# Causal latent attention with rotary keys, LoRA experts and a gated output

A Trainium2 kernel in raw Bass, and a series of changes to it. Each change is traced through the code, then its result is given.

`prepare` normalises the input tiles, computes the latent, rotary and routed LoRA projections, and stores keys, values, a linear branch and turned queries in DRAM. `attend` sweeps 16 units, each a couple of 256 queries with 8 heads, over its key tiles: one CORNER and one LATE pair on the diagonal, then FULL pairs below it. For each half of a pair the tensor engine writes `score_ps`, the scalar engine takes the exponential, the vector engine clips it, the two engines sum and split it, and the tensor engine accumulates weighted values in `out_ps`. FULL pairs use 64-row tiles in a straight part and a crossed part that swap PSUM banks, ordered by `score_straight` and `weigh_straight`. `combine` merges the output weights, scales and projects the heads and applies a sigmoid gate; counted semaphores order all engines and DMAs.

## The inputs

The reference program's inputs, by name, type and shape:

~~~text
L0_attn_x: float32 [1, 2048, 512]
L0_attn_W_DQ: float32 [128, 512]
L0_attn_W_UQ: float32 [2048, 128]
L0_attn_W_QR: float32 [1024, 128]
L0_attn_W_DKV: float32 [128, 512]
L0_attn_W_UK: float32 [2048, 128]
L0_attn_W_UV: float32 [2048, 128]
L0_attn_W_KR: float32 [64, 512]
L0_attn_W_O: float32 [512, 2048]
L0_ffn_weight: float32 [512, 512]
L0_ffn_lora_A: float32 [8, 16, 512]
L0_ffn_lora_B: float32 [8, 512, 16]
L0_ffn_router_w: float32 [8, 512]
~~~

## The kernel

This version passes the check below. Parts that the changes do not touch are left out, as marked.

~~~python
from contextlib import ExitStack
import concourse.bass as bass
from concourse import mybir
from concourse.alu_op_type import AluOpType as ALU
ACT = mybir.ActivationFunctionType
AX = mybir.AxisListType
F32 = mybir.dt.float32
F32R = mybir.dt.float32r
P = 128
SEQ = 2048
DIM = 512
KC = DIM // P
TILES = SEQ // P
HEADS = 16
LAT = 128
ROT = 64
HALF = ROT // 2
EXPERTS, RANK = 8, 16
ER = EXPERTS * RANK
LORA_SCALE = 32.0 / RANK
EPS = 1e-5
QK_SCALE = (P + ROT) ** -0.5
CLIP = 80.0
P_MAX = 2.718281828459045 ** (CLIP * QK_SCALE)
P_MIN = 2.718281828459045 ** (-CLIP * QK_SCALE)
GROUP = 4
GROUPS = TILES // GROUP
GT = GROUP * P
C_BASE = 0
C_A = DIM
C_ROUTER = C_A + ER
C_KV = C_ROUTER + EXPERTS
C_Q = C_KV + LAT
C_KR = C_Q + LAT
C_ALL = C_KR + 2 * ROT
SMALL = C_Q - C_A
COUPLES = TILES // 2
CT = 2 * P
UNITS = 2 * COUPLES
UHEADS = HEADS // 2
HQ = UHEADS * CT
HW = HQ // 2
HH = UHEADS // 2
SK = 4 * P
SV = 2 * P
def since(eng, sem, count):
    if not isinstance(count, int) or count > 0:
        eng.wait_ge(sem, count)
def raw(ap):
    return ap.bitcast(F32)
class Persistent:
    def __init__(self, nc, ctx):
        def sb(name, shape, dt):
            return ctx.enter_context(nc.sbuf_tensor(name, shape, dt))
# ... lines 55 to 64 left out
class Top:
    def __init__(self, nc, ctx):
        self.head_rows = ctx.enter_context(nc.sbuf_tensor("head_rows", [P, HQ], F32, side="right"))
        self.sums = ctx.enter_context(nc.sbuf_tensor("sums", [P, 512], F32, side="right"))
        with ExitStack() as lent:
            self.q_h, self.q_l, self.rot_hh, self.rot_l0 = (
                lent.enter_context(nc.sbuf_tensor(name, [P, HQ], F32R, side="right"))
                for name in ("q_h0", "q_l0", "rot_hh0", "rot_l0"))
            self.total = lent.enter_context(nc.sbuf_tensor("total0", [P, HQ], F32, side="right"))
        self.wo = ctx.enter_context(nc.sbuf_tensor("wo", [P, HEADS, DIM], F32, side="right"))
        self.uv = ctx.enter_context(nc.sbuf_tensor("uv", [P, HEADS, LAT], F32, side="right"))
def prepare(nc, keep, x, w_all, w_uq, w_uk, w_qr, lora_b, cos, sin, keys, values, linear, turned_out):
    ctx = ExitStack()
    with ctx:
        def sb(name, shape, dt=F32):
            return ctx.enter_context(nc.sbuf_tensor(name, shape, dt))
        def ps(name, shape):
            return ctx.enter_context(nc.psum_tensor(name, shape, F32))
        def sem(name):
            return ctx.enter_context(nc.semaphore(name))
# ... lines 85 to 93 left out
        b_l = sb("b_l", [P, DIM], F32R)
        xt_h = sb("xt_h", [P, KC, GT], F32R)
        xt_l = sb("xt_l", [P, KC, GT], F32R)
        key_out = sb("key_out", [P, GROUP, 3 * P], F32R)
        value_out = sb("value_out", [P, GROUP, SV], F32R)
        small = sb("small", [P, GROUP, ER + EXPERTS])
        turn_h = sb("turn_h", [P, GROUP, P], F32R)
        turn_l = sb("turn_l", [P, GROUP, P], F32R)
        weighted = sb("weighted", [P, GROUP, ER])
        rot_a = sb("rot_a", [P, GT])
        rot_b = sb("rot_b", [P, GT])
        ident = sb("ident", [P, P])
        prod = [[w_stage[:, 2 * n + m // 2, (m % 2) * 512:(m % 2 + 1) * 512] for m in range(4)] for n in range(2)]
        rot_f = [x_all[:, 8 + 2 * n:10 + 2 * n, :] for n in range(2)]
        rot_hl = [x_all[:, 4 * n:4 * n + 4, :].bitcast(F32R).rearrange("p (w e) n -> p w e n", w=2) for n in range(2)]
        stats = sb("stats", [P, GROUP, 6])
        moments = sb("moments", [P, GROUP, 2])
        deviation = sb("deviation", [P, GROUP])
        rstd = sb("rstd", [P, GROUP])
        eps = sb("eps", [P, 1])
        warm = sb("warm", [P, 1])
        order = sb("order", [P, EXPERTS])
        r1 = sb("r1", [P, GROUP])
        rt = [sb(f"rt{n}", [P, GROUP, EXPERTS]) for n in range(5)]
        rw = sb("rw", [P, GROUP, EXPERTS])
        base_ps = ps("base_ps", [P, GROUP, DIM])
        turn_ps = ps("turn_ps", [P, 2, 512])
        work_ps = ps("work_ps", [P, 2, 512])
        x_first = [sem(f"x_first{a}") for a in range(GROUP)]
        x_next, x_late = sem("x_next"), sem("x_late")
        w_in = [sem(f"w_in{c}") for c in range(KC)]
        uqk_in, rest_in, qr_in = sem("uqk_in"), sem("rest_in"), sem("qr_in")
        constants = sem("constants")
        cleared = sem("cleared")
        absorbed = sem("absorbed")
        absorb_high = sem("absorb_high")
        absorb_split = sem("absorb_split")
        w_high, w_low = sem("w_high"), sem("w_low")
        rest_high, rest_low = sem("rest_high"), sem("rest_low")
        stats_done, var_done = sem("stats_done"), sem("var_done")
        dev_done, rstd_done = sem("dev_done"), sem("rstd_done")
        norm_done = sem("norm_done")
        lora_turned = sem("lora_turned")
        lora_high = sem("lora_high")
# ... lines 138 to 161 left out
        WORK = GROUP + 3
        ROUTER = 15
        ROPE = 5
        KEY_STORES = 9
        block = ctx.enter_context(nc.Block())
        @block.sync
        def _(sp):
            def load_x(g, signal):
                sp.dma_start(x_all[:, g * GROUP:(g + 1) * GROUP, :],
                             x[g * GT:(g + 1) * GT, :].rearrange("(a p) n -> p a n", p=P)).then_inc(signal, 16)
            for a in range(GROUP):
                sp.dma_start(x_all[:, a, :], x[a * P:(a + 1) * P, :]).then_inc(x_first[a], 16)
            for c in range(KC):
                sp.dma_start(w_stage[:, c, :], w_all[c * P:(c + 1) * P, :]).then_inc(w_in[c], 16)
            sp.dma_start(uq, w_uq).then_inc(uqk_in, 16)
            sp.dma_start(uk, w_uk).then_inc(uqk_in, 16)
            load_x(1, x_next)
            sp.dma_start(b_stage[:, :], lora_b).then_inc(rest_in, 16)
            sp.dma_start(keep.cos[:, 0:SEQ], cos).then_inc(rest_in, 16)
            sp.dma_start(keep.sin[:, 0:SEQ], sin).then_inc(rest_in, 16)
            sp.dma_start(qr_stage[:, :], w_qr).then_inc(qr_in, 16)
            sp.wait_ge(absorbed, 2)
            load_x(2, x_late)
            sp.wait_ge(x_late, 16)
            load_x(3, x_late)
            def store_rows(g):
                sp.wait_ge(work_used, WORK * g + GROUP)
                sp.dma_start(values[bass.ds(g * GROUP, GROUP), :, :].rearrange("a p n -> p a n"),
                             raw(value_out[:, :, :])).then_inc(values_out, 16)
                sp.wait_ge(rope_s, ROPE * (g + 1))
                out = keys[bass.ds(g * GROUP, GROUP), :, :]
                sp.dma_start(out[:, :, 0:2 * P].rearrange("a p n -> p a n"),
                             raw(key_out[:, :, 0:2 * P])).then_inc(keys_out, 16)
                for n in range(4):
                    for block in (2, 3):
                        to = (n // 2) ^ (block - 2)
                        rows = out[:, to * ROT:(to + 1) * ROT, block * P:(block + 1) * P].rearrange("a (f e) n -> e f a n", e=2)
                        sp.dma_start(rows[n % 2], raw(key_out[n * HALF:(n + 1) * HALF, :, 2 * P:3 * P])).then_inc(keys_out, 16)
            with sp.Fori(0, GROUPS - 1) as g:
                store_rows(g)
                sp.wait_ge(y_done, GROUP * (g + 1))
                sp.dma_start(linear[bass.ds(g * GROUP, GROUP), :, :].rearrange("a p n -> p a n"),
                             y[:, :, :]).then_inc(y_out, 16)
            store_rows(GROUPS - 1)
            for n in range(2):
                sp.wait_ge(r_low, n + 1)
                sp.dma_start(turned_out[n].rearrange("w p n -> p w n"),
                             raw(rot_hl[n]).rearrange("p w e n -> p w (e n)")).then_inc(turned_stored, 16)
            for a in range(GROUP):
                t = (GROUPS - 1) * GROUP + a
                sp.wait_ge(y_done, t + 1)
                sp.dma_start(linear[t], y[:, a, :]).then_inc(y_out, 16)
            sp.wait_ge(turned_stored, 32)
            sp.wait_ge(keys_out, 16 * KEY_STORES * GROUPS)
            sp.wait_ge(values_out, 16 * GROUPS)
            sp.wait_ge(y_out, 16 * (GROUPS - 1 + GROUP))
        @block.gpsimd
        def _(pool):
            nc.gpsimd.memset(ident[:, :], 0.0).then_inc(cleared, 1)
            nc.gpsimd.memset(keep.causal[:, :], P_MAX).then_inc(cleared, 1)
            nc.gpsimd.memset(eps[:, :], EPS).then_inc(constants, 1)
            for e in range(EXPERTS):
                nc.gpsimd.memset(order[:, e:e + 1], float(EXPERTS - e)).then_inc(constants, 1)
            for t in (keep.cos, keep.sin, raw(keep.cq_h[:, :]), raw(keep.cq_l[:, :])):
                nc.gpsimd.memset(t[:, SEQ:SEQ + CT], 0.0).then_inc(constants, 1)
            pool.wait_ge(cleared, 2)
            nc.gpsimd.affine_select(out=ident[:, :], in_=ident[:, :], compare_op=ALU.not_equal, fill=1.0,
                                    base=0, pattern=[[-1, P]], channel_multiplier=1).then_inc(constants, 1)
            nc.gpsimd.affine_select(out=keep.causal[:, :], in_=keep.causal[:, :], compare_op=ALU.is_ge, fill=0.0,
                                    base=0, pattern=[[1, CT]], channel_multiplier=-1).then_inc(constants, 1)
            nc.gpsimd.memset(keep.ones[:, :], 1.0).then_inc(constants, 1)
        CONSTANTS = 1 + EXPERTS + 4 + 3
        @block.tensor
        def _(pe):
# ... lines 236 to 251 left out
            def rotary(n, banks):
# ... lines 253 to 257 left out
                mm.then_inc(r_scored, 1)
            def group(g, first=False, last=False):
                for a in range(GROUP):
                    pe.wait_ge(turn_used, GROUP * g + a + 1)
# ... lines 262 to 311 left out
                for a in range(GROUP):
                    pe.matmul(base_ps[:, a, :], turn_h[:, a, :], b_h[:, :], start=False, stop=False)
                    pe.matmul(base_ps[:, a, :], turn_l[:, a, :], b_h[:, :], start=False, stop=False)
                    pe.matmul(base_ps[:, a, :], turn_h[:, a, :], b_l[:, :], start=False,
                              stop=True).then_inc(linear_done, 1)
                if not last:
                    for a in range(2, GROUP):
# ... lines 319 to 324 left out
        def _(act):
# ... lines 326 to 337 left out
            def turn_x(a, n):
                act.wait_ge(turned, n + a + 1)
                nc.scalar.copy(xt_h[:, :, a * P:(a + 1) * P],
                               turn_ps[:, a % 2, :].rearrange("p (c t) -> p c t", c=KC)).then_inc(turn_high, 1)
            for a in range(GROUP):
                if a < KC - 1:
                    w_high_part(a + 1)
                turn_x(a, 0)
            def group(g, first=False, last=False):
                since(act, values_out, 16 * g)
                for a in range(GROUP):
# ... lines 349 to 389 left out
        def _(dve):
            tiles_seen = dve.alloc_register("tiles_seen")
            dve.reg_mov(tiles_seen, GROUP)
            def statistics(g, first=False):
                for a in range(GROUP):
                    if first:
                        dve.wait_ge(x_first[a], 16)
                    t = bass.ds(g * GROUP + a, 1)
                    nc.vector.bn_stats(stats[:, a, :], x_all[:, t, :].rearrange("p a n -> p (a n)")).then_inc(stats_done, 1)
                dve.wait_ge(stats_done, tiles_seen)
                dve.reg_add(tiles_seen, tiles_seen, GROUP)
# ... lines 401 to 403 left out
            def inverses(g):
                dve.wait_ge(dev_done, g + 1)
                nc.vector.reciprocal(rstd[:, :], deviation[:, :]).then_inc(rstd_done, 1)
                dve.wait_ge(rstd_done, g + 1)
            def normalise(g, a):
                t = g * GROUP + a
                nc.vector.tensor_scalar(xn[:, a, :], x_all[:, bass.ds(t, 1), :].rearrange("p a n -> p (a n)"),
                                        moments[:, a, 0:1], rstd[:, a:a + 1],
                                        ALU.subtract, ALU.mult).then_inc(norm_done, 1)
            def turn_x(a, n):
                dve.wait_ge(turn_high, n + a + 1)
# ... lines 415 to 429 left out
            dve.wait_ge(constants, CONSTANTS)
            def group(g, first=False, last=False):
                for a in range(GROUP):
                    dve.wait_ge(work_high, (WORK - 1) * g + a + 1)
# ... lines 434 to 468 left out
                nc.vector.scalar_tensor_tensor(out=rw[:, :, :], in0=rest[:, :, :], scalar=LORA_SCALE, in1=most,
                                               op0=ALU.mult, op1=ALU.mult).then_inc(shares_done, 1)
                dve.wait_ge(shares_done, g + 1)
                nc.vector.tensor_tensor(
                    weighted[:, :, :].rearrange("p a (e r) -> p (a e) r", r=RANK),
                    small[:, :, 0:ER].rearrange("p a (e r) -> p a e r", r=RANK),
                    rw[:, :, :].rearrange("p a e -> p (a e)").unsqueeze(2).to_broadcast([P, GROUP * EXPERTS, RANK]),
                    ALU.mult).then_inc(weighted_done, 1)
                assert step[0] == ROUTER
                if first:
# ... lines 479 to 489 left out
                nc.vector.tensor_tensor(rot_a[0:ROT, :], work_ps[0:ROT, 0, :], keep.cos[0:ROT, bass.ds(g * GT, GT)],
                                        ALU.mult).then_inc(rope_s, 1)
                nc.vector.tensor_tensor(rot_b[0:ROT, :], work_ps[ROT:P, 0, :], keep.sin[ROT:P, bass.ds(g * GT, GT)],
                                        ALU.mult).then_inc(work_used, 1)
                dve.wait_ge(work_used, WORK * (g + 1))
                nc.vector.tensor_tensor(rot_a[0:HALF, :], rot_a[0:HALF, :], rot_b[0:HALF, :],
# ... lines 496 to 531 left out
            def turn_queries(n, banks):
# ... lines 533 to 535 left out
                for out, rows, angle in zip(prod[n], (even, odd, even, odd), (cos, sin, sin, cos)):
                    nc.vector.tensor_tensor(out.rearrange("p (g t) -> p g t", g=2), rows, angle, ALU.mult).then_inc(r_read, 1)
            def add_queries(n):
                dve.wait_ge(r_read, 4 * n + 4)
# ... lines 540 to 549 left out
FULL, CORNER, LATE = range(3)
class Unit:
    def __init__(self, couple, par, added):
        self.couple, self.par = couple, par
        self.added = added
# ... lines 555 to 559 left out
def sweep(eng, pair):
    def two(t, unit, k, prev):
        pair(t, unit, k, 0, FULL, prev)
        pair(t + 1, unit, k + 1, 1, FULL, FULL)
    def units(m, before, added, prev):
        for par in range(2):
            unit = Unit(m, par, added + par * (4 * m + 2))
# ... lines 567 to 587 left out
PAIRS = 2 * COUPLES * (COUPLES + 1)
EARLY = UNITS - 2
SPREADS = 4
def attend(nc, keep, top, keys, values, turned, w_uv, w_o, heads_out, sums_out, inverses):
    ctx = ExitStack()
    with ctx:
        def sb(name, shape, dt=F32):
            return ctx.enter_context(nc.sbuf_tensor(name, shape, dt))
        def sem(name):
            return ctx.enter_context(nc.semaphore(name))
# ... lines 598 to 606 left out
        total = [top.total, sb("total1", [P, HQ])]
        head_rows, sums = top.head_rows, top.sums
        prod = [sb(f"prod{n}", [P, 512]) for n in range(4)]
        rot_f = sb("rot_f", [P, 2, 512])
        rot_hl = sb("rot_hl", [P, 2, 2, 512], F32R)
        early_sums = sb("early_sums", [EARLY * UHEADS, CT])
        score_ps = ctx.enter_context(nc.psum_tensor("score_ps", [P, 2, HW], F32))
        out_ps = ctx.enter_context(nc.psum_tensor("out_ps", [P, 4, 512], F32))
        zeroed = sem("zeroed")
        keys_in, values_in = sem("keys_in"), sem("values_in")
        scored = sem("scored")
        exp_done = sem("exp_done")
        clipped = sem("clipped")
        high_done = sem("high_done")
        begun = sem("begun")
        summed = sem("summed")
        split = sem("split")
        weighed = sem("weighed")
        out_read = sem("out_read")
        score_straight, weigh_straight = sem("score_straight"), sem("weigh_straight")
        q_scored = sem("q_scored")
        q_high = sem("q_high")
        q_split = sem("q_split")
        r_scored = sem("r_scored")
        r_read = sem("r_read")
# ... lines 632 to 654 left out
        def _(sp):
            loads_before = sp.alloc_register("loads_before")
            def pair(t, unit, k, slot, kind, prev):
                loaded = 16 * t
                if not isinstance(t, int):
                    sp.reg_mov(loads_before, loaded)
                    loaded = sp.snap(loads_before, min_val=0, max_val=16 * PAIRS)
                since(sp, scored, 2 * (t - 1))
                since(sp, keys_in, loaded)
                sp.dma_start(raw(key_slot[slot][:, :]), one_of(keys, k)).then_inc(keys_in, 16)
                since(sp, weighed, 2 * (t - 1))
                since(sp, values_in, loaded)
                sp.dma_start(raw(value_slot[slot][:, :]), one_of(values, k)).then_inc(values_in, 16)
            sweep(sp, pair)
            sp.wait_ge(heads_stored, 16 * (UNITS - 1))
            sp.wait_ge(sums_stored, 16 * (UNITS - 1))
            sp.wait_ge(weights_in, 32)
            sp.wait_ge(inverses_out, 16)
        @block.gpsimd
        def _(pool):
            for n in range(2):
                for c in range(2):
                    rest = slice((1 - c) * ROT, (2 - c) * ROT)
                    nc.gpsimd.memset(chunks(raw(rot_l0[n][rest, :]))[:, :, c, :], 0.0).then_inc(zeroed, 1)
            def store(n):
                pool.wait_ge(out_read, 2 * n + 2)
                pool.dma_start(one_of(heads_out, n), head_rows[:, :]).then_inc(heads_stored, 16)
                pool.wait_ge(sums_read, n + 1)
                pool.dma_start(one_of(sums_out, n).rearrange("(q g) t -> q (g t)", g=2),
                               sums[0:P:32, :]).then_inc(sums_stored, 16)
            queries = pool.alloc_register("queries")
            pool.reg_mov(queries, 3)
            def during(n, par, first=False, has_next=True, has_second=True):
                if has_next:
                    since(pool, passed, 16 * n)
                    pool.wait_ge(q_scored, queries)
                    pool.reg_add(queries, queries, 2)
                    gather(pool, n + 1, 1 - par, scattered)
                if not first:
                    store(n - 1)
                if has_second:
                    pool.wait_ge(r_step, 4 * n + 4)
                    pool.dma_start(turned[bass.ds(n + 2, 1), :, :, :].rearrange("a w p n -> p (a w) n"),
                                   raw(rot_hl[:, :, :, :]).rearrange("p w e n -> p w (e n)")).then_inc(passed, 16)
            during(0, 0, first=True)
            during(1, 1)
            with pool.Fori(1, COUPLES - 1) as m:
                for par in range(2):
                    during(2 * m + par, par)
            during(UNITS - 2, 0, has_second=False)
            pool.wait_ge(sums_stored, 16 * EARLY)
            pool.dma_start(early_sums[:, :], sums_out[0:EARLY].rearrange("u h t -> (u h) t")).then_inc(early_in, 16)
            pool.wait_ge(scored, 2 * (PAIRS - 2 * COUPLES) + 1)
            pool.dma_start(top.wo[:, :, :], w_o).then_inc(weights_in, 16)
            during(UNITS - 1, 1, has_next=False, has_second=False)
            pool.wait_ge(summed_up, UNITS - 1)
            pool.dma_start(top.uv[:, :, :], w_uv.rearrange("p (h l) -> p h l", h=HEADS)).then_inc(weights_in, 16)
            pool.wait_ge(inverted, 1)
            pool.dma_start(inverses[0:EARLY].rearrange("u h t -> (u h) t"), early_sums[:, :]).then_inc(inverses_out, 16)
        @block.tensor
        def _(pe):
            def latent(couple, heads, half):
                tokens = bass.ds(couple * CT, CT)
                for h in range(HH):
# ... lines 719 to 723 left out
                mm.then_inc(q_scored, 1)
            def rotary(couple, heads):
                tokens = bass.ds(couple * CT, CT)
                for n in range(4):
# ... lines 728 to 733 left out
            def sum_up(par, bank):
# ... lines 735 to 737 left out
                mm.then_inc(summed_up, 1)
            def scores(half, par, slot, kind):
                key_high, key_low, *key_rot = (key_slot[slot][:, n * P:(n + 1) * P] for n in range(4))
                def columns(buffer, c):
# ... lines 742 to 745 left out
                for c in range(1 if kind == LATE else 2):
# ... lines 747 to 751 left out
                    if kind == LATE:
                        mm.then_inc(score_straight, 1)
                    if kind == LATE:
                        lows = columns(rot_l0[par], c)
                        for n in range(2):
                            mm = pe.matmul(out[:, n * CT:(n + 1) * CT].rearrange("p (h t) -> p h t", t=P), key_rot[n],
                                           lows[:, 2 * n:2 * n + 2, :], start=False, stop=n == 1)
                    else:
                        mm = pe.matmul(out, key_rot[c], columns(rot_l0[par], c), start=False, stop=True)
                mm.then_inc(scored, 1)
            ROWS = (slice(0, ROT), slice(ROT, P))
            def half_scores(full, half, par, slot, crossed):
                if crossed:
                    pe.wait_ge(score_straight, full + half + 1)
                key_high, key_low, *key_rot = (key_slot[slot][:, n * P:(n + 1) * P] for n in range(4))
                blocks = [(key_high, key_high, q_h), (key_high, key_high, q_l), (key_low, key_low, q_h)]
                if crossed:
                    blocks.append((key_rot[1], key_rot[0], rot_hh))
                else:
                    blocks += [(key_rot[0], key_rot[1], rot_hh), (key_rot[0], key_rot[1], rot_l0)]
                for n, (upper, lower, moving) in enumerate(blocks):
                    for r, keys_of in enumerate((upper, lower)):
                        c = 1 - r if crossed else r
                        mm = pe.matmul(score_ps[:, half, c * 512:(c + 1) * 512], keys_of[ROWS[r], :],
                                       moving[par][ROWS[r], half * HW + c * 512:half * HW + (c + 1) * 512],
                                       start=n == 0 and not crossed, stop=n == len(blocks) - 1 and crossed)
                mm.then_inc(scored if crossed else score_straight, 1)
            def half_weigh(full, t, half, slot, kind, crossed):
                if crossed:
                    pe.wait_ge(weigh_straight, full + half + 1)
                else:
                    pe.wait_ge(values_in, 16 * (t + 1))
                    pe.wait_ge(split, 2 * t + half + 1)
                    pe.wait_ge(weighed, 2 * t + half - 1)
                high, low = value_slot[slot][:, 0:P], value_slot[slot][:, P:SV]
                for n, (values_of, weights) in enumerate(((high, prob_h), (high, prob_l), (low, prob_h))):
                    for r in range(2):
                        c = 1 - r if crossed else r
                        out = out_ps[:, 2 * half + c, :]
                        moving = weights[half][ROWS[r], c * 512:(c + 1) * 512]
                        if kind == LATE:
                            out = out.rearrange("p (h t) -> p h t", t=CT)[:, :, P:CT]
                            moving = weights[half][ROWS[r], c * CT:(c + 1) * CT].rearrange("p (h t) -> p h t", t=P)
                        mm = pe.matmul(out, values_of[ROWS[r], :], moving, start=False, stop=False)
                mm.then_inc(weighed if crossed else weigh_straight, 1)
            def weigh(t, half, slot, kind, last, turned_before=None):
                pe.wait_ge(split, 2 * t + half + 1)
                high, low = value_slot[slot][:, 0:P], value_slot[slot][:, P:SV]
                first = kind == CORNER
                for c in range(2):
                    if turned_before is not None:
                        pe.wait_ge(r_read, 4 * turned_before + 2 * c + 2)
                    out = out_ps[:, 2 * half + c, :]
                    cols = slice(c * 512, (c + 1) * 512)
                    p_h, p_l = prob_h[half][:, cols], prob_l[half][:, cols]
                    if kind == LATE:
                        out = out.rearrange("p (h t) -> p h t", t=CT)[:, :, P:CT]
                        cols = slice(c * 256, (c + 1) * 256)
                        p_h, p_l = (p[half][:, cols].rearrange("p (h t) -> p h t", t=P) for p in (prob_h, prob_l))
                    pe.matmul(out, high, p_h, start=first, stop=False)
                    mm = pe.matmul(out, high, p_l, start=False, stop=False)
                    if c == 0 and first:
                        mm.then_inc(weigh_straight, 1)
                    mm = pe.matmul(out, low, p_h, start=False, stop=last)
                mm.then_inc(weighed, 1)
            def pair(t, unit, k, slot, kind, prev):
                n, par = unit.n, unit.par
                pe.wait_ge(keys_in, 16 * (t + 1))
                if kind == FULL:
                    full = unit.added + 2 * k + 2
                    for half in range(2):
                        since(pe, exp_done, 2 * t - 1 + half)
                        for crossed in (False, True):
                            half_scores(full, half, par, slot, crossed)
                            half_weigh(full, t - 1, half, 1 - slot, prev, crossed)
                    return
                if kind == CORNER:
                    pe.wait_ge(q_split, 2 * n + 2)
                    pe.wait_ge(first_scattered, 16 * SPREADS)
                    since(pe, scattered, 16 * SPREADS * n)
                if kind == LATE and unit.has_next:
                    pe.wait_ge(q_split, 2 * n + 3)
                since(pe, exp_done, 2 * t - 1)
                scores(0, par, slot, kind)
                if prev in (LATE, FULL):
                    pe.wait_ge(values_in, 16 * t)
                    weigh(t - 1, 0, 1 - slot, prev, kind == CORNER)
                if kind == LATE and unit.has_next:
# ... lines 840 to 846 left out
                if kind == CORNER:
                    if prev is not None:
                        pe.wait_ge(summed, unit.added)
                        pe.wait_ge(out_read, 2 * n - 1)
                        sum_up(1 - par, out_ps[:, 0, :])
                    if unit.has_next:
                        for half in range(2):
                            pe.wait_ge(exp_done, 2 * t + 1 + half)
                            latent(unit.next_couple, 1 - par, half)
                    pe.wait_ge(values_in, 16 * (t + 1))
# ... lines 857 to 866 left out
            for half in range(2):
                weigh(PAIRS - 1, half, 1, FULL, True)
            pe.wait_ge(exp_done, 2 * PAIRS)
            pe.wait_ge(summed, 2 * (PAIRS - UNITS))
            sum_up(1, score_ps[:, 0, 0:512])
        @block.scalar
        def _(act):
# ... lines 874 to 881 left out
            def read_sums(n, bank):
                act.wait_ge(summed_up, n + 1)
                since(act, sums_stored, 16 * n)
                nc.scalar.copy(sums[:, :], bank[:, 0:512]).then_inc(sums_read, 1)
            def pair(t, unit, k, slot, kind, prev):
                n, par = unit.n, unit.par
                width = HW // 2 if kind == LATE else HW
                def exponential(half):
# ... lines 890 to 893 left out
                    if kind == FULL:
                        act.wait_ge(summed, unit.added + 2 * k + half + 1)
                    if kind == CORNER and prev is not None:
                        act.wait_ge(summed, unit.added + half - 1)
                    nc.scalar.activation(prob[half][:, 0:width], score_ps[:, half, 0:width], ACT.Exp,
                                         scale=QK_SCALE).then_inc(exp_done, 1)
                def high(half):
                    act.wait_ge(clipped, 2 * t + half + 1)
                    since(act, weighed, 2 * t + half - 1)
                    nc.scalar.copy(prob_h[half][:, 0:width], prob[half][:, 0:width]).then_inc(high_done, 1)
                def begin(half):
                    since(act, summed_up, n - 1)
                    act.wait_ge(clipped, 2 * t + half + 1)
                    nc.scalar.copy(total[par][:, half * HW:(half + 1) * HW], prob[half][:, :]).then_inc(begun, 1)
                if kind != CORNER:
# ... lines 909 to 937 left out
        def _(dve):
# ... lines 939 to 943 left out
            def turn(n, couple):
# ... lines 945 to 948 left out
                for out, rows, angle in zip(prod, (even, even, odd, odd), (cos, sin, sin, cos)):
                    nc.vector.tensor_tensor(out[:, :].rearrange("p (g t) -> p g t", g=2), rows, angle,
                                            ALU.mult).then_inc(r_read, 1)
            def add_turned(n):
                dve.wait_ge(r_read, 4 * n + 4)
                nc.vector.tensor_tensor(rot_f[:, 0, :], prod[0][:, :], prod[2][:, :], ALU.subtract).then_inc(r_step, 1)
                nc.vector.tensor_tensor(rot_f[:, 1, :], prod[1][:, :], prod[3][:, :], ALU.add).then_inc(r_step, 1)
            def split_turned(n):
# ... lines 957 to 959 left out
                dve.wait_ge(r_step, 4 * n + 3)
                nc.vector.tensor_tensor(rot_hl[:, 1, :, :], rot_f[:, :, :], rot_hl[:, 0, :, :],
                                        ALU.subtract).then_inc(r_step, 1)
            def by_head(half, kind):
                tokens = P if kind == LATE else CT
                return prob[half][:, 0:HH * tokens].rearrange("p (h t) -> p h t", t=tokens)
            def clip(t, n, half, kind):
                p = prob[half][:, 0:HH * (P if kind == LATE else CT)]
                dve.wait_ge(exp_done, 2 * t + half + 1)
                if kind == FULL:
                    nc.vector.tensor_scalar(p, p, P_MIN, P_MAX, ALU.max, ALU.min).then_inc(clipped, 1)
                    return
                tokens = P if kind == LATE else CT
                heads = by_head(half, kind)
                limit = keep.causal[:, 0:tokens].unsqueeze(1).to_broadcast([P, HH, tokens])
                nc.vector.scalar_tensor_tensor(out=heads, in0=heads, scalar=P_MIN, in1=limit,
                                               op0=ALU.max, op1=ALU.min).then_inc(clipped, 1)
            def add(t, par, half, kind):
                sums = total[par][:, half * HW:(half + 1) * HW].rearrange("p (h t) -> p h t", t=CT)
                sums = sums[:, :, P if kind == LATE else 0:CT]
                dve.wait_ge(clipped, 2 * t + half + 1)
                nc.vector.tensor_tensor(sums, sums, by_head(half, kind), ALU.add).then_inc(summed, 1)
            def low(t, half, kind):
                p, p_h, p_l = (b[half][:, 0:HH * (P if kind == LATE else CT)] for b in (prob, prob_h, prob_l))
                dve.wait_ge(high_done, 2 * t + half + 1)
                nc.vector.tensor_tensor(p_l, p, p_h, ALU.subtract).then_inc(split, 1)
            def pair(t, unit, k, slot, kind, prev):
                n, par = unit.n, unit.par
                clip(t, n, 0, kind)
                if prev == LATE:
                    dve.wait_ge(begun, 2 * n if kind == CORNER else 2 * n + 2)
                if prev == FULL:
                    dve.wait_ge(summed, unit.added - 2 if kind == CORNER else unit.added + 2 * k)
                if prev in (LATE, FULL):
                    add(t - 1, 1 - par if kind == CORNER else par, 1, prev)
# ... lines 995 to 998 left out
                if kind == FULL:
                    dve.wait_ge(summed, unit.added + 2 * k + 1)
                if kind != CORNER:
                    add(t, par, 0, kind)
# ... lines 1003 to 1025 left out
def combine(nc, top, x, heads_in, sums_in, inverses, linear, out):
    ctx = ExitStack()
    with ctx:
        def sb(name, shape, dt=F32):
            return ctx.enter_context(nc.sbuf_tensor(name, shape, dt))
        def sem(name):
            return ctx.enter_context(nc.semaphore(name))
        SCALED, SPLIT = (4, 7), (10, 13)
# ... lines 1034 to 1044 left out
        merge_ps = ctx.enter_context(nc.psum_tensor("merge_ps", [P, 4, DIM], F32))
        sum_ps = ctx.enter_context(nc.psum_tensor("sum_ps", [P, 2, DIM], F32))
# ... lines 1047 to 1072 left out
        def _(sp):
            def load_rows(t, par):
                since(sp, rows_split, 2 * (t - 1))
                tokens = slice(par * P, (par + 1) * P)
                for half in range(2):
                    unit, heads = bass.ds(t - par + half, 1), slice(half * UHEADS, (half + 1) * UHEADS)
                    sp.dma_start(rows[par][:, heads, :], heads_in[unit, :, :].rearrange(
                        "a p (h t) -> (a p) h t", t=CT)[:, :, tokens]).then_inc(rows_in[par], 16)
            def load_scale(t, par):
                sp.dma_start(scale[par][0:1, :, :], inverses[bass.ds(t - par, 2), :, par * P:(par + 1) * P].rearrange(
                    "u h t -> (u h) t").unsqueeze(0)).then_inc(scale_in[par], 16)
            def load_rest(t, par):
                since(sp, finished, t - 1)
                sp.dma_start(x_in[par][:, :], tile_of(x_tiles, t)).then_inc(gate_in[par], 16)
                sp.dma_start(lin_in[par][:, :], tile_of(linear, t)).then_inc(gate_in[par], 16)
            def store(t, par):
                sp.wait_ge(finished, t + 1)
                sp.dma_start(tile_of(out_tiles, t), result[par][:, :]).then_inc(stored[par], 16)
            for par in range(2):
                load_rows(par, par)
                load_scale(par, par)
                load_rest(par, par)
            sp.dma_start(tile_of(heads_in, UNITS - 1), top.head_rows[:, :]).then_inc(last_stored, 16)
            sp.dma_start(sums_in[UNITS - 1].rearrange("(q g) t -> q (g t)", g=2), top.sums[0:P:32, :]).then_inc(last_stored, 16)
            sp.wait_ge(last_stored, 32)
            sp.dma_start(late_sums[:, :], sums_in[EARLY:UNITS].rearrange("u h t -> (u h) t")).then_inc(sums_loaded, 16)
            sp.wait_ge(inverted, 1)
            sp.dma_start(inverses[EARLY:UNITS].rearrange("u h t -> (u h) t"), late_sums[:, :]).then_inc(inverses_stored, 16)
            sp.wait_ge(inverses_stored, 16)
            with sp.Fori(0, COUPLES - 1) as n:
                for par in range(2):
                    load_rows(2 * n + par + 2, par)
                    load_scale(2 * n + par + 2, par)
                    load_rest(2 * n + par + 2, par)
                    store(2 * n + par, par)
            for par in range(2):
                store(TILES - 2 + par, par)
            for par in range(2):
                sp.wait_ge(stored[par], 16 * COUPLES)
        @block.gpsimd
        def _(pool):
            loaded = [pool.alloc_register(f"loaded{n}") for n in range(2)]
            for register in loaded:
                pool.reg_mov(register, 16)
            with pool.Fori(0, COUPLES):
                for par in range(2):
                    pool.wait_ge(scale_in[par], loaded[par])
                    pool.reg_add(loaded[par], loaded[par], 16)
                    nc.gpsimd.partition_broadcast(scale[par][:, :, :], scale[par][0:1, :, :], channels=P).then_inc(scale_spread[par], 1)
        @block.tensor
        def _(pe):
            for h in range(HEADS):
                since(pe, merge_split, h - 3)
                pe.matmul(merge_ps[:, h % 4, :], top.uv[:, h, :], top.wo[:, h, :], start=True, stop=True).then_inc(merged, 1)
            def couple(n, first=False):
                for par in range(2):
                    t = 2 * n + par
                    since(pe, times[par], n)
                    for half in range(2):
                        pe.wait_ge(rows_split, 2 * t + half + 1)
                        for h in range(half * UHEADS, (half + 1) * UHEADS):
                            if first and par == 0:
                                pe.wait_ge(merge_split, h + 1)
                            pe.matmul(sum_ps[:, par, :], rows_h[par][:, h, :], merged_h[:, h, :], start=(h == 0), stop=False)
                            pe.matmul(sum_ps[:, par, :], rows_h[par][:, h, :], merged_l[:, h, :], start=False, stop=False)
                            mm = pe.matmul(sum_ps[:, par, :], rows_l[par][:, h, :], merged_h[:, h, :],
                                           start=False, stop=(h == HEADS - 1))
                    mm.then_inc(projected[par], 1)
            couple(0, first=True)
            with pe.Fori(1, COUPLES) as n:
                couple(n)
        @block.scalar
        def _(act):
            def high_half(t, par, half):
                heads = slice(half * UHEADS, (half + 1) * UHEADS)
                act.wait_ge(scaled, 2 * t + half + 1)
                nc.scalar.copy(rows_h[par][:, heads, :], rows[par][:, heads, :]).then_inc(rows_high, 1)
            def high_rows(t, par, n):
                since(act, projected[par], n)
                for half in range(2):
                    high_half(t, par, half)
            def gates(par, n):
                act.wait_ge(gate_in[par], 32 * (n + 1))
                since(act, times[par], n)
                nc.scalar.activation(gate[par][:, :], lin_in[par][:, :], ACT.Sigmoid).then_inc(sigmoid, 1)
            for h in range(HEADS):
                if h - 2 in SCALED:
                    high_half(0, 0, SCALED.index(h - 2))
                act.wait_ge(merged, h + 1)
                nc.scalar.copy(merged_h[:, h, :], merge_ps[:, h % 4, :]).then_inc(merge_high, 1)
            gates(0, 0)
            high_rows(1, 1, 0)
            gates(1, 0)
            with act.Fori(1, COUPLES) as n:
                for par in range(2):
                    high_rows(2 * n + par, par, n)
                    gates(par, n)
# ... lines 1170 to 1222 left out
def program(nc, x, w_all, w_uq, w_uk, w_qr, lora_b, w_uv, w_o, cos, sin, out):
    keys = nc.dram_tensor("keys", [TILES, P, SK], F32, kind="Internal").ap()
    values = nc.dram_tensor("values", [TILES, P, SV], F32, kind="Internal").ap()
    linear = nc.dram_tensor("linear", [TILES, P, DIM], F32, kind="Internal").ap()
    heads_rows = nc.dram_tensor("heads_rows", [UNITS, P, HQ], F32, kind="Internal").ap()
    sums = nc.dram_tensor("sums_rows", [UNITS, UHEADS, CT], F32, kind="Internal").ap()
    inverses = nc.dram_tensor("inverses", [UNITS, UHEADS, CT], F32, kind="Internal").ap()
    turned = nc.dram_tensor("turned", [UNITS, 2, P, 1024], F32, kind="Internal").ap()
# ... lines 1231 to 1237 left out
def layout(L0_attn_x, L0_attn_W_DQ, L0_attn_W_UQ, L0_attn_W_QR, L0_attn_W_DKV, L0_attn_W_UK, L0_attn_W_UV,
# ... lines 1239 to 1244 left out
    def by_head(w):
        return w.reshape(HEADS, P, LAT).transpose(1, 0, 2).reshape(P, HEADS * LAT)
    w_qr = L0_attn_W_QR.reshape(2, 4, 2, HALF, 2, LAT).transpose(5, 0, 4, 2, 1, 3).reshape(LAT, 2 * GT)
    inv_freq = np.float32(10000.0) ** (-np.arange(0, ROT, 2, dtype=np.float32) / np.float32(ROT))
    angle = np.tile(inv_freq[:, None] * np.arange(SEQ, dtype=np.float32)[None, :], (P // HALF, 1))
# ... lines 1250 to 1256 left out
def kernel(**inputs):
# ... lines 1258 to 1262 left out
    args = [nc.dram_tensor(n, a.shape, mybir.dt.from_np(a.dtype), kind="ExternalInput").ap() for n, a in arrays.items()]
    args.append(nc.dram_tensor("out", (SEQ, DIM), F32, kind="ExternalOutput").ap())
# ... lines 1265 to 1268 left out
~~~

## The check

Each version is built for the chip and then run in the instruction-level simulator with its race detector on. The run must end, and the outputs must be finite and agree with the reference within bounds. A version can fail by a data race (a PSUM bank conflict among them), a semaphore race, a deadlock, NaN or inf, wrong values, a read of memory that it has not written, or a refusal by the build. The simulator fills memory that was never written with NaN and refuses most reads of bytes that still belong to an earlier tile.

## Change 1, to the kernel above

~~~diff
--- before.py
+++ after.py
@@ -778,7 +778,7 @@
                 mm.then_inc(scored if crossed else score_straight, 1)
             def half_weigh(full, t, half, slot, kind, crossed):
                 if crossed:
-                    pe.wait_ge(weigh_straight, full + half + 1)
+                    pe.wait_ge(weigh_straight, 2 * full + half + 1)
                 else:
                     pe.wait_ge(values_in, 16 * (t + 1))
                     pe.wait_ge(split, 2 * t + half + 1)
~~~

The change doubles the `full` term in the `weigh_straight` count that the crossed part of `half_weigh` waits for. Two things are to be checked: whether the increments from CORNER `weigh` and straight `half_weigh` issued before each wait reach the new count, and whether crossed matmuls into `out_ps` start only after the straight ones of the same half have finished.

A unit of couple m makes `4 * m + 2` increments of `summed`, two per non-CORNER pair. Units 0 and 1 therefore hold one CORNER and one LATE pair each, and the first FULL pair is `t = 6` in unit 2, with `unit.added` 4 and `k` 0, so `full` is 6. `weigh` increments `weigh_straight` once per half of a CORNER pair, 6 over three units. The straight `half_weigh` of half 0 makes 7. The crossed call asks for 2 * 6 + 0 + 1 = 13.

The straight call signals through `mm.then_inc(weighed if crossed else weigh_straight, 1)`. Its increment is the seventh, so a wait for 13 would keep the crossed matmuls behind the straight ones. Order in `out_ps` is not what breaks.

Every further increment sits on a matmul behind this wait, and the Trainium skill's TensorE page has MATMULs start in program order. `weighed` stays at 10, two for each of pairs 0 to 4. At `t = 7` the sync engine's `since(sp, weighed, 2 * (t - 1))` needs 12. Neither queue can move: a deadlock.

Verdict: it deadlocks.

Result: the version deadlocked.

~~~text
DeadlockException: Deadlock detected!
simulate(): machine quiescent with 40 timeline(s) still parked — deadlock:
  core 0 I-1535: parked on SemWait { wait: SyncWait { sync_type: semaphore, id: 164, ant_name: Some("weighed"), wait_mode: sem_ge_imm, wait_value: Some(12), wait_reg: None }, receive_overhead_ns: 0 }
  core 0 I-2571: parked on DeviceAcquire { device: Engine { engine: PE, component: WAIT_STAGE }, role: OTHER, parts: DeviceParts { mask: 65535, mode: 0 } }
  core 0 I-2571: parked on SemWait { wait: SyncWait { sync_type: semaphore, id: 167, ant_name: Some("weigh_straight"), wait_mode: sem_ge_imm, wait_value: Some(13), wait_reg: None }, receive_overhead_ns: 29 }
  core 0 I-2572: parked on DeviceAcquire { device: Engine { engine: PE, component: WAIT_STAGE }, role: OTHER, parts: DeviceParts { mask: 65535, mode: 0 } }
[cut]
~~~

## Change 2, to the kernel above

~~~diff
--- before.py
+++ after.py
@@ -218,7 +218,7 @@
         @block.gpsimd
         def _(pool):
             nc.gpsimd.memset(ident[:, :], 0.0).then_inc(cleared, 1)
-            nc.gpsimd.memset(keep.causal[:, :], P_MAX).then_inc(cleared, 1)
+            nc.gpsimd.memset(keep.causal[:, :], 1.0).then_inc(cleared, 1)
             nc.gpsimd.memset(eps[:, :], EPS).then_inc(constants, 1)
             for e in range(EXPERTS):
                 nc.gpsimd.memset(order[:, e:e + 1], float(EXPERTS - e)).then_inc(constants, 1)
@@ -616,6 +616,7 @@
         keys_in, values_in = sem("keys_in"), sem("values_in")
         scored = sem("scored")
         exp_done = sem("exp_done")
+        bounded = sem("bounded")
         clipped = sem("clipped")
         high_done = sem("high_done")
         begun = sem("begun")
@@ -969,11 +970,11 @@
                 if kind == FULL:
                     nc.vector.tensor_scalar(p, p, P_MIN, P_MAX, ALU.max, ALU.min).then_inc(clipped, 1)
                     return
-                tokens = P if kind == LATE else CT
-                heads = by_head(half, kind)
-                limit = keep.causal[:, 0:tokens].unsqueeze(1).to_broadcast([P, HH, tokens])
-                nc.vector.scalar_tensor_tensor(out=heads, in0=heads, scalar=P_MIN, in1=limit,
-                                               op0=ALU.max, op1=ALU.min).then_inc(clipped, 1)
+                nc.vector.tensor_scalar(p, p, P_MIN, P_MAX, ALU.max, ALU.min).then_inc(bounded, 1)
+                dve.wait_ge(bounded, 4 * n + (2 if kind == LATE else 0) + half + 1)
+                masked = by_head(half, kind)[:, :, 0:P]
+                nc.vector.tensor_tensor(masked, masked, keep.causal[:, 0:P].unsqueeze(1).to_broadcast([P, HH, P]),
+                                        ALU.mult).then_inc(clipped, 1)
             def add(t, par, half, kind):
                 sums = total[par][:, half * HW:(half + 1) * HW].rearrange("p (h t) -> p h t", t=CT)
                 sums = sums[:, :, P if kind == LATE else 0:CT]
~~~

The change fills `keep.causal` with ones and splits the masked `clip` into a clamp signalled on the new `bounded` and a multiply over the first `P` columns per head. Two things are to be checked: whether the awaited `bounded` count equals the clamps issued up to that half, and whether CORNER columns from `P` to `CT` need no mask.

Only the CORNER and LATE paths of `clip` reach the clamp that ends in `.then_inc(bounded, 1)`; FULL signals `clipped` and returns. A unit has one CORNER and one LATE pair of two halves, so 4 * n clamps precede unit n. Its own are 4n + 1 and 4n + 2 for CORNER, 4n + 3 and 4n + 4 for LATE, which is `4 * n + (2 if kind == LATE else 0) + half + 1`. The multiply reads what the clamp wrote on the same engine; the Trainium skill's VectorE page says issue order does not make that safe, and this wait does. `clipped` still rises once per half, now on the multiply, so `high`, `begin` and `add` read finished entries.

The `affine_select` keeps the fill where column minus partition is at least 0. Columns 128 to 255 against partitions 0 to 127 give at least 1, so nothing there was ever masked. LATE has only `P` columns, all inside `masked`. Clamping to [`P_MIN`, `P_MAX`] and multiplying by 1 or 0 gives the values that the old max and min gave.

Verdict: it passes the check.

Result: the version passed the check.

## Change 3, on top of change 2

~~~diff
--- before.py
+++ after.py
@@ -819,7 +819,7 @@
                 n, par = unit.n, unit.par
                 pe.wait_ge(keys_in, 16 * (t + 1))
                 if kind == FULL:
-                    full = unit.added + 2 * k + 2
+                    full = t - 2 * (n + 1)
                     for half in range(2):
                         since(pe, exp_done, 2 * t - 1 + half)
                         for crossed in (False, True):
~~~

The change computes `full` in the FULL branch of the tensor engine's `pair` from `t` and `n` instead of `unit.added` and `k`. Two things are to be checked: whether `full` equals the `score_straight` increments issued before that pair, so that the crossed part of `half_scores` follows its straight part, and whether it equals those on `weigh_straight` for `half_weigh`.

Before FULL pair `t` of unit `n`, `score_straight` receives two increments from each of n + 1 LATE pairs and two from each of t - 2(n + 1) FULL pairs, 2t - 2(n + 1) in all. The new `full` counts the FULL pairs alone, once each. At the first FULL pair, `t` is 6 and `n` is 2: six increments come earlier, yet `full` is 0 and the crossed call of half 0 waits for 1. The LATE pairs have already supplied that.

The straight part ends with rows 64 to 127 of `key_rot[1]` writing columns 512 to 1023 of half 0. With `c = 1 - r`, the crossed part begins with rows 0 to 63 of `key_high` writing the same bank. Between them, straight `half_weigh` waits on `values_in`, `split` and `weighed`, none signalled by the straight scores. The Trainium skill's PSUM page says such row tiles collide unless software orders them, so `score_ps` has a race.

`weigh_straight` is undercounted likewise: six increments from CORNER pairs against a wait for 1. Crossed `half_weigh` is issued after crossed `half_scores`, so `score_ps` is met first.

Verdict: it fails with a data race.

Result: the version failed with a data race.

~~~text
PsumBankConflict: PSUM bank conflict (core 0): PE WRITE(score_ps) and the earlier PE WRITE(score_ps) both use PSUM bank 1, partitions 0-31, and nothing orders them: the earlier instruction is PE instruction #1002 and engine PE is only synchronized with PE instructions through #980. PSUM collision: two Tensor Engine matmuls from different row tiles (stationary operands at SBUF partitions 64 and 0, tiling mode 64x128) write the same PSUM bank quadrant (partitions 0-127 and 0-127) without ordering. The PE array runs different row tiles of one tiling mode concurrently; on trn2 this is NRT error 1004 (PSUM_COLLISION) at 4 or more fp32 columns per matmul and silently wrong sums at 1-2 columns. Order the two with a semaphore wait, or put them on different banks. (neuron-cc's scheduler fences such pairs, in a pass concourse does not run; Tile serializes the accesses to each PSUM bank.)
[cut]
~~~

## Change 4, on top of change 2

~~~diff
--- before.py
+++ after.py
@@ -763,7 +763,7 @@
             ROWS = (slice(0, ROT), slice(ROT, P))
             def half_scores(full, half, par, slot, crossed):
                 if crossed:
-                    pe.wait_ge(score_straight, full + half + 1)
+                    pe.wait_ge(score_straight, 2 * full + half + 1)
                 key_high, key_low, *key_rot = (key_slot[slot][:, n * P:(n + 1) * P] for n in range(4))
                 blocks = [(key_high, key_high, q_h), (key_high, key_high, q_l), (key_low, key_low, q_h)]
                 if crossed:
~~~

The change doubles the `full` term in the `score_straight` count that the crossed part of `half_scores` waits for. Two things are to be checked: whether crossed matmuls into `score_ps` start only after the straight ones of the same half have finished, and whether the increments from LATE `scores` and straight `half_scores` issued before each wait reach the new count.

In the straight part, row tile r writes bank `c = r` of its half; in the crossed part `c = 1 - r` sends it to the other bank. The straight part's last matmul increments `score_straight`. At the first FULL pair, `t = 6` in unit 2 with `unit.added` 4 and `k` 0, `full` is 6 and that increment for half 0 is the seventh. A wait for more than seven cannot release the crossed matmuls early, so no collision in `score_ps` arises.

The increments available are two from each of three LATE pairs, one per `scores` call, and one from the straight `half_scores` of half 0: 7. Couple 0 has no FULL pair to add any. The wait `2 * full + half + 1` asks for 13. All other increments belong to matmuls queued behind it, and MATMULs start in program order.

The crossed `half_weigh` for pair 5 is behind it too, so `weighed` stays at 10, two for each of pairs 0 to 4. The sync engine at `t = 7` needs 12 from `since(sp, weighed, 2 * (t - 1))`. The tensor engine waits on its own later work and the loads wait on the tensor engine: a deadlock.

Verdict: it deadlocks.

Result: the version deadlocked.

~~~text
DeadlockException: Deadlock detected!
simulate(): machine quiescent with 41 timeline(s) still parked — deadlock:
  core 0 I-1535: parked on SemWait { wait: SyncWait { sync_type: semaphore, id: 165, ant_name: Some("weighed"), wait_mode: sem_ge_imm, wait_value: Some(12), wait_reg: None }, receive_overhead_ns: 0 }
  core 0 I-2562: parked on DeviceAcquire { device: Engine { engine: PE, component: WAIT_STAGE }, role: OTHER, parts: DeviceParts { mask: 65535, mode: 0 } }
  core 0 I-2562: parked on SemWait { wait: SyncWait { sync_type: semaphore, id: 167, ant_name: Some("score_straight"), wait_mode: sem_ge_imm, wait_value: Some(13), wait_reg: None }, receive_overhead_ns: 29 }
  core 0 I-2563: parked on DeviceAcquire { device: Engine { engine: PE, component: WAIT_STAGE }, role: OTHER, parts: DeviceParts { mask: 65535, mode: 0 } }
[cut]
~~~

## Change 5, on top of change 2

~~~diff
--- before.py
+++ after.py
@@ -218,7 +218,7 @@
         @block.gpsimd
         def _(pool):
             nc.gpsimd.memset(ident[:, :], 0.0).then_inc(cleared, 1)
-            nc.gpsimd.memset(keep.causal[:, :], 1.0).then_inc(cleared, 1)
+            nc.gpsimd.memset(keep.causal[:, :], P_MAX).then_inc(cleared, 1)
             nc.gpsimd.memset(eps[:, :], EPS).then_inc(constants, 1)
             for e in range(EXPERTS):
                 nc.gpsimd.memset(order[:, e:e + 1], float(EXPERTS - e)).then_inc(constants, 1)
~~~

The change sets the fill of `keep.causal` to `P_MAX` instead of 1.0, while `clip` still multiplies by that buffer. Two things are to be checked: whether the `affine_select` on `keep.causal` runs after its memset through `cleared`, and whether the `ALU.mult` in `clip` leaves unmasked `prob` entries on the same scale as the other entries added into `total`.

The two memsets of `ident` and `keep.causal` each increment `cleared`, and `pool.wait_ge(cleared, 2)` stands before both `affine_select` calls. The select on `keep.causal` therefore reads a finished fill, keeps it where column minus partition is at least 0 and writes 0.0 elsewhere. The buffer ends up holding `P_MAX` or 0.0 with its order intact.

`clip` first clamps `prob` to [`P_MIN`, `P_MAX`], then multiplies `by_head(half, kind)[:, :, 0:P]` by that buffer. `QK_SCALE` is 192 ** -0.5, so `P_MAX` is e ** 5.77, about 322. Each kept entry in those columns grows 322 times. CORNER columns from `P` on and all FULL entries are only clamped.

Take the first query of a couple's second tile. Its CORNER keys enter `total` through `begin` unscaled, while its one unmasked LATE key enters through `add` 322 times too large. `prob_h` and `prob_l` carry the same mixture into `weigh` and `half_weigh`. The factor is not common to the query's keys, so dividing by the sum cannot cancel it, and the attention output is wrong.

Verdict: it gives wrong values.

Result: the version gave wrong values.

~~~text
output 0 (1, 2048, 512): relative error 6.624e-01 (under 2e-2 is asked for); farthest at (0, 128, 419): -25.196977615356445 for 1.7211518287658691
~~~
